# Re-pacing the interleaved side stages around the attention pipeline: a fill rule with a floor and a ceiling, finer router and close pieces, and the value matmuls one unit later

A Trainium2 kernel in Tile, reviewed for correctness before it was run.

## The reference

~~~python
import numpy as np
import jax
import jax.numpy as jnp
def _softmax(x, axis=-1):
    return jax.nn.softmax(x, axis=axis)
def _gelu(x):
    return jax.nn.gelu(x, approximate=True)
def _silu(x):
    return jax.nn.silu(x)
def _sigmoid(x):
    return jax.nn.sigmoid(x)
def _layernorm(x, axis=-1, eps=1e-05):
    m = jnp.mean(x, axis=axis, keepdims=True)
    v = jnp.var(x, axis=axis, keepdims=True)
    return (x - m) / jnp.sqrt(v + eps)
def _scatter_add(tgt, idx, src, axis=0):
    return tgt.at[idx].add(src)
def _segment_sum(src, seg, n):
    return jax.ops.segment_sum(src, seg, n)
kernel_name = 'mk_xattn_ffn_d1_seqx_r4_061976'
def setup_inputs(seed: int=0):
    np.random.seed(seed)
    _w = jnp.asarray
    def _rec_inputs():
        import jax
        import jax.numpy as jnp
        _rk = jax.random.key(seed)
        x = 7.22e-05 + 1 * jax.random.normal(jax.random.fold_in(_rk, 1), (8, 256, 512), jnp.float32)
        _lenS = 256 - jax.random.randint(jax.random.fold_in(_rk, 7), (8,), 0, max(1, 256 // 4) + 1, jnp.int32)
        _lenS2 = 256 - jax.random.randint(jax.random.fold_in(_rk, 8), (8,), 0, max(1, 256 // 4) + 1, jnp.int32)
        _ctx_2048P = jax.random.normal(jax.random.fold_in(_rk, 11), (8, 16, 512), jnp.float32)
        _ctx_2048c = jax.random.dirichlet(jax.random.fold_in(_rk, 511), 0.3 * jnp.ones((16,), jnp.float32), (8, 256))
        _ctx_2048t = jnp.einsum('bsk,bkd->bsd', _ctx_2048c, _ctx_2048P)
        _ctx_2048t = _ctx_2048t * jax.lax.rsqrt(jnp.mean(jnp.square(_ctx_2048t)) + 1e-12) * 0.953939
        ctx_2048 = 4.13588e-05 + 0.999923 * (_ctx_2048t + 0.3 * jax.random.normal(jax.random.fold_in(_rk, 611), (8, 256, 512), jnp.float32))
        return (x, ctx_2048)
    x, ctx_2048 = _rec_inputs()
    def _L0_xattn_setup():
        import jax, jax.numpy as jnp
        import numpy as np
        import math
        EMBED = 512
        HEADS = 32
        GROUPS = 8
        GROUP_HEADS = HEADS // GROUPS
        HEAD_DIM = EMBED // HEADS
        B, S = (4, 256)
        key = jax.random.key(seed)
        ks = jax.random.split(key, 8)
        sc = 0.02
        return {'q': jax.random.normal(ks[0], (B, S, EMBED), jnp.float32), 'k': jax.random.normal(ks[1], (B, S, EMBED), jnp.float32), 'v': jax.random.normal(ks[2], (B, S, EMBED), jnp.float32), 'Wq': jax.random.normal(ks[3], (EMBED, EMBED), jnp.float32) * sc, 'Wk': jax.random.normal(ks[4], (GROUPS * HEAD_DIM, EMBED), jnp.float32) * sc, 'Wv': jax.random.normal(ks[5], (GROUPS * HEAD_DIM, EMBED), jnp.float32) * sc, 'Wfc': jax.random.normal(ks[6], (EMBED, EMBED), jnp.float32) * sc, 'bfc': jnp.zeros((EMBED,), jnp.float32)}
    _L0_xattn_all = _L0_xattn_setup()
    _L0_xattn_in = {k: v for k, v in _L0_xattn_all.items() if k in ('Wq', 'Wk', 'Wv', 'Wfc', 'bfc')}
    del _L0_xattn_all
    def _L0_ffn_setup():
        import jax, jax.numpy as jnp
        import numpy as np
        N_EXPERTS = 8
        TOP_K = 2
        N_GROUP = 4
        TOPK_GROUP = 2
        ROUTED_SCALE = 1.0
        def _group_limited_topk(scores):
            T, N = scores.shape
            E = N // N_GROUP
            group_scores = scores.reshape(T, N_GROUP, E).max(axis=-1)
            _, gidx = jax.lax.top_k(group_scores, TOPK_GROUP)
            gmask = jax.nn.one_hot(gidx, N_GROUP, dtype=scores.dtype).sum(1)
            smask = jnp.repeat(gmask, E, axis=1)
            masked = jnp.where(smask > 0, scores, jnp.zeros((), scores.dtype))
            topk_w, topk_i = jax.lax.top_k(masked, TOP_K)
            return (topk_w, topk_i)
        key = jax.random.key(seed)
        ks = jax.random.split(key, 8)
        B, S, H, F, FS, N = (2, 256, 512, 352, 704, N_EXPERTS)
        std = jnp.float32(0.02)
        return {'hidden_states': jax.random.normal(ks[0], (B, S, H), jnp.float32), 'gate_weight': jax.random.normal(ks[1], (N, H), jnp.float32) * std, 'gate_w': jax.random.normal(ks[2], (N, F, H), jnp.float32) * std, 'up_w': jax.random.normal(ks[3], (N, F, H), jnp.float32) * std, 'down_w': jax.random.normal(ks[4], (N, H, F), jnp.float32) * std, 'sh_gate_w': jax.random.normal(ks[5], (FS, H), jnp.float32) * std, 'sh_up_w': jax.random.normal(ks[6], (FS, H), jnp.float32) * std, 'sh_down_w': jax.random.normal(ks[7], (H, FS), jnp.float32) * std}
    _L0_ffn_all = _L0_ffn_setup()
    _L0_ffn_in = {k: v for k, v in _L0_ffn_all.items() if k in ('gate_weight', 'gate_w', 'up_w', 'down_w', 'sh_gate_w', 'sh_up_w', 'sh_down_w')}
    del _L0_ffn_all
    return {'x': x, 'ctx_2048': ctx_2048, 'L0_xattn_Wq': _L0_xattn_in['Wq'], 'L0_xattn_Wk': _L0_xattn_in['Wk'], 'L0_xattn_Wv': _L0_xattn_in['Wv'], 'L0_xattn_Wfc': _L0_xattn_in['Wfc'], 'L0_xattn_bfc': _L0_xattn_in['bfc'], 'L0_ffn_gate_weight': _L0_ffn_in['gate_weight'], 'L0_ffn_gate_w': _L0_ffn_in['gate_w'], 'L0_ffn_up_w': _L0_ffn_in['up_w'], 'L0_ffn_down_w': _L0_ffn_in['down_w'], 'L0_ffn_sh_gate_w': _L0_ffn_in['sh_gate_w'], 'L0_ffn_sh_up_w': _L0_ffn_in['sh_up_w'], 'L0_ffn_sh_down_w': _L0_ffn_in['sh_down_w']}
def reference(x, ctx_2048, L0_xattn_Wq, L0_xattn_Wk, L0_xattn_Wv, L0_xattn_Wfc, L0_xattn_bfc, L0_ffn_gate_weight, L0_ffn_gate_w, L0_ffn_up_w, L0_ffn_down_w, L0_ffn_sh_gate_w, L0_ffn_sh_up_w, L0_ffn_sh_down_w):
    import jax
    import jax.numpy as jnp
    def _L0_xattn_ref(q, k, v, Wq, Wk, Wv, Wfc, bfc):
        import jax, jax.numpy as jnp
        import numpy as np
        import math
        EMBED = 512
        HEADS = 32
        GROUPS = 8
        GROUP_HEADS = HEADS // GROUPS
        HEAD_DIM = EMBED // HEADS
        B, S = (4, 256)
        N, S_, _ = q.shape
        qh = (q @ Wq.T).reshape(N, S_, HEADS, HEAD_DIM).transpose(0, 2, 1, 3)
        kh = (k @ Wk.T).reshape(N, S_, GROUPS, HEAD_DIM).transpose(0, 2, 1, 3)
        vh = (v @ Wv.T).reshape(N, S_, GROUPS, HEAD_DIM).transpose(0, 2, 1, 3)
        kh = jnp.repeat(kh, GROUP_HEADS, axis=1)
        vh = jnp.repeat(vh, GROUP_HEADS, axis=1)
        score = jnp.einsum('bhqd,bhkd->bhqk', qh, kh) / math.sqrt(HEAD_DIM)
        attn = jax.nn.softmax(score, axis=-1)
        out = jnp.einsum('bhqk,bhkd->bhqd', attn, vh)
        out = out.transpose(0, 2, 1, 3).reshape(N, S_, EMBED)
        return out @ Wfc.T + bfc
    def _L0_ffn_ref(hidden_states, gate_weight, gate_w, up_w, down_w, sh_gate_w, sh_up_w, sh_down_w):
        import jax, jax.numpy as jnp
        import numpy as np
        N_EXPERTS = 8
        TOP_K = 2
        N_GROUP = 4
        TOPK_GROUP = 2
        ROUTED_SCALE = 1.0
        def _group_limited_topk(scores):
            T, N = scores.shape
            E = N // N_GROUP
            group_scores = scores.reshape(T, N_GROUP, E).max(axis=-1)
            _, gidx = jax.lax.top_k(group_scores, TOPK_GROUP)
            gmask = jax.nn.one_hot(gidx, N_GROUP, dtype=scores.dtype).sum(1)
            smask = jnp.repeat(gmask, E, axis=1)
            masked = jnp.where(smask > 0, scores, jnp.zeros((), scores.dtype))
            topk_w, topk_i = jax.lax.top_k(masked, TOP_K)
            return (topk_w, topk_i)
        B, S, H = hidden_states.shape
        h = hidden_states.reshape(-1, H)
        logits = h.astype(jnp.float32) @ gate_weight.astype(jnp.float32).T
        scores = jax.nn.softmax(logits, axis=-1)
        topk_w, topk_i = _group_limited_topk(scores)
        topk_w = (topk_w * ROUTED_SCALE).astype(h.dtype)
        wmat = (jax.nn.one_hot(topk_i, N_EXPERTS, dtype=topk_w.dtype) * topk_w[..., None]).sum(axis=1)
        g = jnp.einsum('th,nfh->ntf', h, gate_w)
        u = jnp.einsum('th,nfh->ntf', h, up_w)
        e = jnp.einsum('ntf,nhf->nth', jax.nn.silu(g) * u, down_w)
        routed = jnp.einsum('nth,tn->th', e, wmat)
        sg = h @ sh_gate_w.T
        su = h @ sh_up_w.T
        shared = jax.nn.silu(sg) * su @ sh_down_w.T
        return (routed + shared).reshape(B, S, H)
    x = x + _L0_xattn_ref(_layernorm(x, axis=-1), ctx_2048, ctx_2048, L0_xattn_Wq, L0_xattn_Wk, L0_xattn_Wv, L0_xattn_Wfc, L0_xattn_bfc)
    x = x + _L0_ffn_ref(_layernorm(x, axis=-1), L0_ffn_gate_weight, L0_ffn_gate_w, L0_ffn_up_w, L0_ffn_down_w, L0_ffn_sh_gate_w, L0_ffn_sh_up_w, L0_ffn_sh_down_w)
    return x
_drawn_inputs = setup_inputs
def setup_inputs(seed=0):
    import zlib
    import numpy as np
    out = dict(_drawn_inputs(seed))
    spreads = {'L0_xattn_bfc': (0.0, 0.1)}
    factors = {'L0_xattn_Wq': 7.54,
     'L0_xattn_Wk': 7.594,
     'L0_ffn_gate_weight': 5.648,
     'L0_ffn_gate_w': 4.899,
     'L0_ffn_up_w': 4.799,
     'L0_ffn_down_w': 4.803,
     'L0_ffn_sh_gate_w': 4.299,
     'L0_ffn_sh_up_w': 4.216,
     'L0_ffn_sh_down_w': 4.208}
    for name, (base, spread) in spreads.items():
        noise = np.random.default_rng([zlib.crc32(name.encode()), seed]).standard_normal(out[name].shape)
        drawn = base * np.exp(spread * noise) if base else spread * noise
        out[name] = jnp.asarray(drawn.astype(out[name].dtype))
    for name, factor in factors.items():
        out[name] = (out[name] * factor).astype(out[name].dtype)
    return out
~~~

## The kernel before

This version passed the check below.

~~~python
from contextlib import ExitStack
import concourse.bass as bass
import concourse.tile as tile
from concourse import mybir
from concourse.masks import make_identity
from concourse._compat import with_exitstack
F32 = mybir.dt.float32
I32 = mybir.dt.int32
ENG = mybir.EngineType
AF = mybir.ActivationFunctionType
ALU = mybir.AluOpType
AX = mybir.AxisListType
P = 128
B, S, D = 8, 256, 512
NT = B * S
NTT = NT // P
NC = D // P
QC = S // P
H, KVH, HD = 32, 8, 16
GH = H // KVH
NG = KVH // 4
KA = HD + 1
N_EXP, F = 8, 352
FS = 704
N_SH = FS // F
FCH = [(0, 128), (128, 128), (256, 96)]
TB = 512
NTB = NT // TB
TOP_K = 2
S_R = NT + P
N_TILE = TOP_K * NT // P - 1 + N_EXP
W = 528
W_ID = D + N_EXP
EPS = 1e-5
PSUM = bass.MemoryType.PSUM
PAUSE = 0.01, False
LAG = 4
UNITS = 8
LEAD = 0.02
@with_exitstack
def xattn_ffn(
    ctx: ExitStack,
    tc: tile.TileContext,
    x: bass.AP,
    ctxT: bass.AP,
    wq: bass.AP,
    wkv: bass.AP,
    wfc: bass.AP,
    bfc: bass.AP,
    wgate: bass.AP,
    wsg: bass.AP,
    wsd: bass.AP,
    wgu: bass.AP,
    wd: bass.AP,
    out: bass.AP,
):
    nc = tc.nc
    ctx.enter_context(tc.manual_schedule(engines={ENG.PE, ENG.Activation, ENG.DVE, ENG.SP}))
    keep = ctx.enter_context(tc.tile_pool(name="keep", bufs=1))
    dram = ctx.enter_context(tc.tile_pool(name="dram", bufs=1, space=bass.MemoryType.DRAM))
    ps_m = ctx.enter_context(tc.tile_pool(name="ps_m", bufs=3, space=PSUM))
    right = ctx.enter_context(ExitStack())
    left = ctx.enter_context(ExitStack())
    ident = keep.tile([P, P], F32, name="ident")
    make_identity(nc, ident)
    t_exp = keep.tile([P, N_TILE], I32, name="t_exp")
    t_row = keep.tile([P, N_TILE], I32, name="t_row")
    t_one = keep.tile([P, N_TILE, N_EXP], F32, name="t_one")
    rows = dram.tile([N_EXP * S_R + P, W], F32, name="rows")
    feed = Shared(right, tc, ps_m, wsg, wsd, out)
    tail = attention(
        left, tc, ps_m, feed, x, ctxT, wq, wkv, wfc, bfc, wgate, out, ident,
        rows, t_exp, t_row, t_one,
    )
    left.close()
    routed(ctx, tc, ps_m, wgu, wd, ident, rows, t_exp, t_row, t_one, out, tail, right)
class Shared:
    TOTAL = (6 * 2 + 2 * 3) * 1.72
    def __init__(self, ph, tc, ps_m, wsg, wsd, out):
        self.nc, self.ps_m, self.wsg, self.wsd, self.out = tc.nc, ps_m, wsg, wsd, out
        wp = ph.enter_context(tc.tile_pool(name="wsh", bufs=1, side="right"))
        self.sums = ph.enter_context(tc.tile_pool(name="sums", bufs=2, side="right"))
        self.act = ph.enter_context(tc.tile_pool(name="act", bufs=1, side="right"))
        self.work = ph.enter_context(tc.tile_pool(name="sg", bufs=2, side="right"))
        self.gu = [
            [wp.tile([P, NC, F], F32, name=f"{n}{e}") for n in ("gate", "up")] for e in range(N_SH)
        ]
        self.down = [wp.tile([P, len(FCH), D], F32, name=f"wsd{e}") for e in range(N_SH)]
        self.hT, self.acc = {}, {}
    def load(self):
        nc = self.nc
        for e in range(N_SH):
            for k in range(2):
                nc.sync.dma_start(self.gu[e][k], self.wsg[e, :, k])
        for e in range(N_SH):
            nc.sync.dma_start(self.down[e], self.wsd[e])
    def pieces(self, b):
        nc, ps_m = self.nc, self.ps_m
        hT = self.hT.pop(b)
        act = self.act.tile([P, N_SH, len(FCH), S], F32, tag="act", name=f"act{b}")
        for e in range(N_SH):
            for fc, (f0, fn) in enumerate(FCH):
                ps = ps_m.tile([P, 2, S], F32, tag="m", name=f"gu{b}_{e}_{fc}")
                for i in range(2):
                    for c in range(NC):
                        nc.tensor.matmul(
                            ps[:fn, i],
                            lhsT=self.gu[e][i][:, c, f0 : f0 + fn],
                            rhs=hT[:, c],
                            start=(c == 0),
                            stop=(c == NC - 1),
                        )
                    if i == 0:
                        yield 1.72, True
                sg = self.work.tile([P, S], F32, tag="sg", name=f"sg{b}_{e}_{fc}")
                nc.scalar.activation(sg[:fn], ps[:fn, 0], AF.Tanh, scale=0.5)
                nc.vector.scalar_tensor_tensor(
                    sg[:fn], sg[:fn], 1.0, ps[:fn, 0], ALU.add, ALU.mult
                )
                nc.vector.scalar_tensor_tensor(
                    act[:fn, e, fc], sg[:fn], 0.5, ps[:fn, 1], ALU.mult, ALU.mult
                )
                yield 1.72, False
        acc = self.acc.pop(b)
        for q in range(QC):
            ps = ps_m.tile([P, D], F32, tag="m", name=f"o{b}_{q}")
            for e in range(N_SH):
                for fc, (_, fn) in enumerate(FCH):
                    nc.tensor.matmul(
                        ps,
                        lhsT=act[:fn, e, fc, q * P : (q + 1) * P],
                        rhs=self.down[e][:fn, fc],
                        start=(e == 0 and fc == 0),
                        stop=(e == N_SH - 1 and fc == len(FCH) - 1),
                    )
                    if (e, fc) in ((0, 1), (1, 0)):
                        yield 1.72, True
            nc.vector.tensor_add(acc[q], ps, acc[q])
            t0 = (b * QC + q) * P
            nc.sync.dma_start(self.out[t0 : t0 + P, :], acc[q])
            yield 1.72, False
class Stage:
    def __init__(self, pieces, total, start, due):
        self.pieces, self.total, self.start, self.due = pieces, total, start, due
        self.cost, self.over, self.open = 0.0, False, False
    def step(self):
        piece = next(self.pieces, None)
        if piece is None:
            self.over, self.open = True, False
            return 0.0
        cost, self.open = piece
        self.cost += cost
        return cost
    def ahead(self, now):
        return self.cost / self.total - (now - self.start) / (self.due - self.start)
class Others:
    def __init__(self):
        self.stages, self.last, self.credit = [], None, 0.0
    def add(self, *stage):
        s = Stage(*stage)
        self.stages.append(s)
        return s
    def step(self, s):
        if self.last and self.last.open:
            s = self.last
        self.credit -= s.step()
        self.last = s
        if s.over:
            self.stages.remove(s)
    def fill(self, now, amount):
        self.credit = min(self.credit, 0.0) + amount
        while self.credit > 0:
            some = [s for s in self.stages if s.start <= now and s.ahead(now) < LEAD]
            if not some:
                break
            some = [s for s in some if s is not self.last] or some
            self.step(min(some, key=lambda s: s.ahead(now)))
    def finish(self, s):
        while not s.over:
            self.step(s)
    def finish_due(self, now):
        for s in [s for s in self.stages if s.due <= now]:
            self.finish(s)
class Copies:
    def __init__(self, nc):
        self.by = {"ACT": nc.scalar.copy, "DVE": nc.vector.tensor_copy}
        self.free = "ACT"
    def __call__(self, dst, src):
        self.by[self.free](dst, src)
def routed(ctx, tc, ps_m, wgu, wd, ident, rows, t_exp, t_row, t_one, out, tail, right):
    nc = tc.nc
    weights = ctx.enter_context(tc.tile_pool(name="weights", bufs=1, reuse_waits="tile"))
    early = ctx.enter_context(tc.tile_pool(name="early", bufs=2, reuse_waits="tile"))
    ps_g = ctx.enter_context(tc.tile_pool(name="ps_g", bufs=2, space=PSUM, reuse_waits="tile"))
    ps_y = ctx.enter_context(tc.tile_pool(name="ps_y", bufs=1, space=PSUM, reuse_waits="tile"))
    wgu_all = weights.tile([P, N_EXP, NC, 2 * F], F32, name="wgu_all")
    wd_all = weights.tile([P, N_EXP, len(FCH), D], F32, name="wd_all")
    because = "worked out on the chip, at most N_EXP - 1 and N_EXP * S_R"
    def value(table, i, engine, top):
        return nc.values_load(
            table[0:1, i : i + 1],
            engines=(engine,),
            min_val=0,
            max_val=top,
            skip_runtime_bounds_check_because=because,
        )
    def up_weights(e):
        nc.sync.dma_start(wgu_all[:, e], wgu[e])
    def down_weights(e):
        nc.sync.dma_start(wd_all[:, e], wd[e])
    xs, xTs, acts, aTs, exps, w1s, ids = {}, {}, {}, {}, {}, {}, {}
    def load(i):
        first = value(t_row, i, ENG.SP, N_EXP * S_R)
        xs[i] = early.tile([P, W], F32, tag="xs", bufs=3, name=f"xs{i}")
        nc.sync.dma_start(xs[i], rows[bass.ds(first, P), :])
    def turn(i):
        row = xs.pop(i)
        ps = ps_m.tile([P, NC, P], F32, tag="m", name=f"rx{i}")
        for c in range(NC):
            nc.tensor.transpose(ps[:, c], row[:, c * P : (c + 1) * P], ident)
        xTs[i] = early.tile([P, NC, P], F32, tag="xT", name=f"rxT{i}")
        nc.scalar.copy(xTs[i], ps)
        wt = early.tile([P, N_EXP], F32, tag="wt", name=f"rw{i}")
        nc.vector.tensor_mul(wt, row[:, D : D + N_EXP], t_one[:, i])
        w1s[i] = early.tile([P, 1], F32, tag="w1", bufs=5, name=f"rw1_{i}")
        nc.vector.tensor_reduce(w1s[i], wt, AX.X, ALU.add)
        ids[i] = early.tile([P, 1], I32, tag="id", bufs=6, name=f"rid{i}")
        nc.vector.tensor_copy(ids[i], row[:, W_ID : W_ID + 1].bitcast(I32))
    def up(i):
        e = exps[i] = value(t_exp, i, ENG.PE, min(i, N_EXP - 1))
        seen = wgu_all[:, : min(i + 1, N_EXP)]
        gu = [ps_g.tile([P, F], F32, tag=f"g{k}", name=f"rg{i}_{k}") for k in range(2)]
        xT = xTs.pop(i)
        for k in range(2):
            for c in range(NC):
                w = seen[:, bass.ds(e, 1), c, k * F : (k + 1) * F]
                nc.tensor.matmul(
                    gu[k],
                    lhsT=xT[:, c],
                    rhs=w.rearrange("p o f -> p (o f)"),
                    start=(c == 0),
                    stop=(c == NC - 1),
                )
        sg = work.tile([P, F], F32, tag="sg", name=f"rsg{i}")
        nc.scalar.activation(sg, gu[0], AF.Silu)
        acts[i] = work.tile([P, F], F32, tag="act", name=f"ract{i}")
        nc.vector.tensor_mul(acts[i], gu[1], sg)
    def turn_act(i):
        a = acts.pop(i)
        ps = ps_m.tile([P, len(FCH), P], F32, tag="m", name=f"ra{i}")
        for fc, (f0, fn) in enumerate(FCH):
            nc.tensor.transpose(ps[:fn, fc], a[:, f0 : f0 + fn], ident)
        aT = aTs[i] = work.tile([P, len(FCH), P], F32, tag="aT", name=f"raT{i}")
        nc.vector.tensor_copy(aT[:, :2], ps[:, :2])
        nc.vector.tensor_copy(aT[: FCH[2][1], 2], ps[: FCH[2][1], 2])
    def down(i):
        e = exps.pop(i)
        seen = wd_all[:, : min(i + 1, N_EXP)]
        o = ps_y.tile([P, D], F32, tag="y", name=f"ro{i}")
        aT = aTs.pop(i)
        for fc, (_, fn) in enumerate(FCH):
            w = seen[:fn, bass.ds(e, 1), fc]
            nc.tensor.matmul(
                o,
                lhsT=aT[:fn, fc],
                rhs=w.rearrange("p o d -> p (o d)"),
                start=(fc == 0),
                stop=(fc == len(FCH) - 1),
            )
        y = work.tile([P, D], F32, tag="y", bufs=3, name=f"ry{i}")
        nc.vector.tensor_scalar(y, o, w1s.pop(i), None, ALU.mult)
        nc.gpsimd.indirect_dma_start(
            out=out,
            out_offset=bass.IndirectOffsetOnAxis(ap=ids.pop(i), axis=0),
            in_=y,
            in_offset=None,
            compute_op=ALU.add,
        )
    up_weights(0)
    up_weights(1)
    for _ in range(2):
        tail.step()
    load(0)
    load(1)
    down_weights(0)
    down_weights(1)
    up_weights(2)
    down_weights(2)
    while tail.cost < 0.8 * tail.total:
        tail.step()
    turn(0)
    while not tail.over:
        tail.step()
    right.close()
    work = ctx.enter_context(
        tc.tile_pool(name="rwork", bufs=2, side="right", reuse_waits="tile")
    )
    for i in range(N_TILE + 2):
        if i + 2 < N_TILE:
            load(i + 2)
        if i + 3 < N_EXP:
            up_weights(i + 3)
            down_weights(i + 3)
        if i + 1 < N_TILE:
            turn(i + 1)
        if i < N_TILE:
            up(i)
        if 0 <= i - 2:
            down(i - 2)
        if 0 <= i - 1 < N_TILE:
            turn_act(i - 1)
def attention(
    ph, tc, ps_m, feed, x, ctxT, wq, wkv, wfc, bfc, wgate, out, ident,
    rows, t_exp, t_row, t_one,
):
    nc = tc.nc
    cp = ph.enter_context(tc.tile_pool(name="aconst", bufs=1))
    p1 = ph.enter_context(tc.tile_pool(name="p1", bufs=1))
    p2 = ph.enter_context(tc.tile_pool(name="p2", bufs=2))
    p3 = ph.enter_context(tc.tile_pool(name="p3", bufs=3))
    small = ph.enter_context(tc.tile_pool(name="small", bufs=2))
    late = ph.enter_context(tc.tile_pool(name="late", bufs=1))
    ps_s = ph.enter_context(tc.tile_pool(name="ps_s", bufs=1, space=PSUM))
    ps_av = ph.enter_context(tc.tile_pool(name="ps_av", bufs=1, space=PSUM))
    nc.scalar.preload_act_table_set("exp_and_others")
    before = late.tile([P, P], F32, name="before")
    ones = late.tile([P, P], F32, name="ones")
    nc.gpsimd.memset(ones, 1.0)
    nc.gpsimd.affine_select(
        out=before,
        in_=ones,
        compare_op=ALU.is_gt,
        fill=0.0,
        base=0,
        pattern=[[1, P]],
        channel_multiplier=-1,
    )
    numbers = late.tile([P, N_EXP + NTT], I32, name="numbers")
    nc.gpsimd.iota(numbers[:, :N_EXP], pattern=[[S_R, N_EXP]], base=0, channel_multiplier=0)
    nc.gpsimd.iota(numbers[:, N_EXP:], pattern=[[P, NTT]], base=0, channel_multiplier=1)
    number_f = late.tile([P, 1], F32, name="number_f")
    nc.vector.tensor_copy(number_f, numbers[:, N_EXP : N_EXP + 1])
    first = late.tile([P, N_EXP], F32, name="first")
    nc.vector.tensor_copy(first, numbers[:, :N_EXP])
    count = late.tile([P, N_EXP], F32, name="count")
    nc.gpsimd.memset(count, 0.0)
    empty = late.tile([P, W], F32, name="empty")
    nc.gpsimd.memset(empty, 0.0)
    nc.gpsimd.iota(
        empty[:, W_ID : W_ID + 1].bitcast(I32), pattern=[[0, 1]], base=NT, channel_multiplier=1
    )
    mhalf = late.tile([P, QC], F32, name="mhalf")
    nc.gpsimd.memset(mhalf, -0.5)
    lower = late.tile([P, N_EXP, N_EXP], F32, name="lower")
    nc.gpsimd.memset(lower, 1.0)
    nc.gpsimd.affine_select(
        out=lower,
        in_=lower,
        compare_op=ALU.is_gt,
        fill=0.0,
        base=0,
        pattern=[[1, N_EXP], [-1, N_EXP]],
        channel_multiplier=0,
    )
    nm = [cp.tile([P, NG, GH, P], F32, name=f"nm{qc}") for qc in range(QC)]
    for t in nm:
        nc.gpsimd.memset(t, 0.0)
    vs = [cp.tile([P, QC, KVH, 32], F32, name=f"v{i}") for i in range(3)]
    for t in vs:
        nc.gpsimd.memset(t, 1.0)
    qtok = [cp.tile([P, NG * GH, 4, 32], F32, name=f"qtok{qc}") for qc in range(QC)]
    for t in qtok:
        nc.gpsimd.memset(t, 0.0)
    ktok = cp.tile([P, QC, KVH, 32], F32, name="ktok")
    nc.gpsimd.memset(ktok, 1.0)
    def load_tiles(pool, b, key, bufs):
        tiles = []
        for q in range(QC):
            t = pool.tile([P, D], F32, tag=f"{key}{q}", bufs=bufs, name=f"{key}{b}_{q}")
            nc.sync.dma_start(t, x[(b * QC + q) * P : (b * QC + q + 1) * P, :])
            tiles.append(t)
        return tiles
    def load_batch(b):
        xt = load_tiles(p2, b, "x", 1)
        cT = p2.tile([P, NC, S], F32, tag="cT", name=f"cT{b}")
        nc.sync.dma_start(cT, ctxT[b])
        return xt, cT
    loaded = {0: load_batch(0)}
    wkv_sb = cp.tile([P, NC, 2 * KVH * HD], F32, name="wkv_sb")
    nc.sync.dma_start(wkv_sb, wkv)
    wq_sb = cp.tile([P, NC, D], F32, name="wq_sb")
    nc.sync.dma_start(wq_sb, wq)
    loaded[1] = load_batch(1)
    bfc_sb = cp.tile([P, D], F32, name="bfc_sb")
    nc.sync.dma_start(bfc_sb, bfc.partition_broadcast(P))
    wg_sb = cp.tile([P, NC, N_EXP], F32, name="wg_sb")
    nc.sync.dma_start(wg_sb, wgate)
    wfc_sb = cp.tile([P, NC, D], F32, name="wfc_sb")
    nc.sync.dma_start(wfc_sb, wfc)
    nc.sync.dma_start(out[NT:, :], empty[:, :D])
    nc.sync.dma_start(rows[N_EXP * S_R :, :], empty)
    def moments(mv, tile_, q, key):
        st = small.tile([P, 6], F32, tag="st", name=f"st{key}_{q}")
        nc.vector.bn_stats(st, tile_)
        nc.vector.bn_aggr(mv[:, q], st)
    def normalised(tiles, mv, b, key, width, bufs):
        rstd = small.tile([P, QC], F32, tag=f"rstd{key}", name=f"rstd{key}{b}")
        nc.vector.tensor_scalar(rstd, mv[:, :, 1], EPS, None, ALU.add)
        nc.gpsimd.tensor_tensor(rstd, rstd, mhalf, ALU.pow)
        normed = []
        for q in range(QC):
            n = small.tile([P, width], F32, tag=f"row{key}", bufs=bufs, name=f"ln{key}{b}_{q}")
            nc.vector.tensor_scalar(
                n[:, :D], tiles[q], mv[:, q, 0:1], rstd[:, q : q + 1], ALU.subtract, ALU.mult
            )
            normed.append(n)
        return normed
    def transposed(row, dst, name):
        ps = ps_m.tile([P, NC, P], F32, tag="m", name=name)
        for c in range(NC):
            nc.tensor.transpose(ps[:, c], row[:, c * P : (c + 1) * P], ident)
        copy(dst, ps)
    copy = Copies(nc)
    qTs, kTs, os_, to_route = {}, {}, {}, {}
    def project(b):
        xt, cT = loaded.pop(b)
        mv = small.tile([P, QC, 2], F32, tag="mva", name=f"mva{b}")
        for q in range(QC):
            moments(mv, xt[q], q, f"a{b}")
        normed = normalised(xt, mv, b, "a", D, 2)
        v = vs[b % 3]
        ps = ps_m.tile([P, QC, 2, KVH, HD], F32, tag="m", name=f"pkv{b}")
        for kc in range(QC):
            for c in range(NC):
                nc.tensor.matmul(
                    ps[:, kc].rearrange("p o g d -> p (o g d)"),
                    lhsT=cT[:, c, kc * P : (kc + 1) * P],
                    rhs=wkv_sb[:, c],
                    start=(c == 0),
                    stop=(c == NC - 1),
                )
            if kc == 0:
                yield 1.72, True
        copy(ktok[:, :, :, 1:KA], ps[:, :, 0])
        copy(v[:, :, :, :HD], ps[:, :, 1])
        yield 1.72, False
        xT = p1.tile([P, NC, S], F32, tag="xT", name=f"xT{b}")
        for q in range(QC):
            transposed(normed[q], xT[:, :, q * P : (q + 1) * P], f"tx{b}_{q}")
            yield 0.44, False
        kT = p3.tile([P, NG, S], F32, tag="kT", name=f"kT{b}")
        kTs[b] = kT
        ps = ps_m.tile([P, NG, S], F32, tag="m", name=f"tk{b}")
        for G in range(NG):
            for kc in range(QC):
                nc.tensor.transpose(
                    ps[:, G, kc * P : (kc + 1) * P],
                    ktok[:, kc, 4 * G : 4 * G + 4].rearrange("p r d -> p (r d)"),
                    ident,
                )
        copy(kT, ps)
        yield 0.44, False
        for qc in range(QC):
            ps = ps_m.tile([P, NG * GH * 4, HD], F32, tag="m", name=f"pq{b}_{qc}")
            for c in range(NC):
                nc.tensor.matmul(
                    ps.rearrange("p h d -> p (h d)"),
                    lhsT=xT[:, c, qc * P : (qc + 1) * P],
                    rhs=wq_sb[:, c],
                    start=(c == 0),
                    stop=(c == NC - 1),
                )
                if c == 1:
                    yield 1.72, True
            to = qtok[qc].rearrange("p g r d -> p (g r) d")
            copy(to[:, :, 1:KA], ps)
            yield 1.72, False
        qT = p3.tile([P, NG, GH, S], F32, tag="qT", bufs=2, name=f"qT{b}")
        qTs[b] = qT
        for qc in range(QC):
            for G in range(NG):
                ps = ps_m.tile([P, GH, P], F32, tag="m", name=f"tq{b}_{qc}_{G}")
                for j in range(GH):
                    nc.tensor.transpose(
                        ps[:, j], qtok[qc][:, G * GH + j].rearrange("p r d -> p (r d)"), ident
                    )
                copy(qT[:, G, :, qc * P : (qc + 1) * P], ps)
                yield 0.44, False
    def unit(k):
        b, k = divmod(k, UNITS)
        G, k = divmod(k, UNITS // NG)
        return b, G, k // QC * 2, k % QC
    def maxima(k):
        b, G, j0, qc = unit(k)
        qT, kT = qTs[b], kTs[b]
        ps = ps_s.tile([P, 4, 2, S], F32, tag="s", name=f"s1_{b}_{G}_{qc}_{j0}")
        for j in range(2):
            for r in range(4):
                band = slice(32 * r, 32 * r + KA)
                nc.tensor.matmul(
                    ps[:, r, j],
                    lhsT=qT[band, G, j0 + j, qc * P : (qc + 1) * P],
                    rhs=kT[band, G],
                    start=True,
                    stop=True,
                )
        to = nm[qc][:, G, j0 : j0 + 2].rearrange("p j (r x) -> p r j x", x=32)
        nc.vector.tensor_reduce(to[:, :, :, 0], ps, AX.X, ALU.max, negate=True)
    def place(k):
        b, G, j0, _ = unit(k)
        ps = ps_m.tile([P, 2, S], F32, tag="m", name=f"tn{b}_{G}_{j0}")
        for j in range(2):
            for qc in range(QC):
                nc.tensor.transpose(ps[:, j, qc * P : (qc + 1) * P], nm[qc][:, G, j0 + j], ident)
        nc.vector.tensor_add(qTs[b][:, G, j0 : j0 + 2], ps, qTs[b][:, G, j0 : j0 + 2])
    def weights(k):
        b, G, j0, kc = unit(k)
        if k % UNITS == 0:
            os_[b] = [
                p2.tile([P, D], F32, tag=f"o{qc}", name=f"o{b}_{qc}") for qc in range(QC)
            ]
        qT, kT = qTs[b], kTs[b]
        ps = ps_s.tile([P, 4, 2, S], F32, tag="s", name=f"s2_{b}_{G}_{kc}_{j0}")
        for r in range(4):
            band = slice(32 * r, 32 * r + KA)
            nc.tensor.matmul(
                ps[:, r],
                lhsT=kT[band, G, kc * P : (kc + 1) * P],
                rhs=qT[band, G, j0 : j0 + 2],
                start=True,
                stop=True,
            )
        ex = p2.tile([P, 4, 2, S], F32, tag="ex", name=f"ex{b}_{G}_{kc}_{j0}")
        nc.scalar.activation(ex, ps, AF.Exp, scale=HD**-0.5)
        return ex
    avs = {}
    def values(k, ex):
        b, G, j0, kc = unit(k)
        if kc == 0:
            avs[k] = ps_av.tile([P, 2, S], F32, tag="av", name=f"av{b}_{G}_{j0}")
        av = avs[k - kc]
        for r in range(4):
            nc.tensor.matmul(
                av[32 * r : 32 * r + 32],
                lhsT=vs[b % 3][:, kc, 4 * G + r],
                rhs=ex[:, r],
                start=(kc == 0),
                stop=(kc == QC - 1),
            )
        if kc == QC - 1:
            sb = avs[k] = p2.tile([P, 2, S], F32, tag="avs", name=f"avs{b}_{G}_{j0}")
            nc.scalar.copy(sb, av)
    def divide(k):
        b, G, j0, _ = unit(k)
        sb = avs.pop(k)
        ps = ps_m.tile([P, QC, 2, 4, 32], F32, tag="m", name=f"to{b}_{G}_{j0}")
        for qc in range(QC):
            for j in range(2):
                nc.tensor.transpose(
                    ps[:, qc, j].rearrange("p r d -> p (r d)"),
                    sb[:, j, qc * P : (qc + 1) * P],
                    ident,
                )
        rec = small.tile([P, QC, 2, 4, 1], F32, tag="rec", name=f"rec{b}_{G}_{j0}")
        nc.vector.reciprocal(rec, ps[:, :, :, :, HD : HD + 1])
        half = D // NG
        for qc in range(QC):
            to = os_[b][qc][:, G * half : (G + 1) * half].rearrange(
                "p (r j d) -> p j r d", r=4, j=GH
            )
            nc.vector.tensor_mul(
                to[:, j0 : j0 + 2],
                ps[:, qc, :, :, :HD],
                rec[:, qc].to_broadcast([P, 2, 4, HD]),
            )
    def close(b):
        acc = feed.acc[b] = load_tiles(feed.sums, b, "acc", 2)
        for q in range(QC):
            nc.gpsimd.tensor_add(acc[q], acc[q], bfc_sb)
        o = os_.pop(b)
        oTs = []
        for qc in range(QC):
            oTs.append(p2.tile([P, NC, P], F32, tag="oT", name=f"oT{b}_{qc}"))
            transposed(o[qc], oTs[qc], f"too{b}_{qc}")
            yield 0.44, False
        mv = small.tile([P, QC, 2], F32, tag="mvf", name=f"mvf{b}")
        for qc in range(QC):
            ps = ps_m.tile([P, D], F32, tag="m", name=f"fc{b}_{qc}")
            for c in range(NC):
                nc.tensor.matmul(
                    ps,
                    lhsT=oTs[qc][:, c],
                    rhs=wfc_sb[:, c],
                    start=(c == 0),
                    stop=(c == NC - 1),
                )
                if c == 1:
                    yield 1.72, True
            nc.vector.tensor_add(acc[qc], ps, acc[qc])
            moments(mv, acc[qc], qc, f"f{b}")
            yield 1.72, False
        n_rows = normalised(acc, mv, b, "f", W, 4)
        for _ in range(2):
            yield PAUSE
        hT = feed.hT[b] = feed.sums.tile([P, NC, S], F32, tag="hT", name=f"hT{b}")
        for qc, n in enumerate(n_rows):
            yield PAUSE
            yield PAUSE
            transposed(n, hT[:, :, qc * P : (qc + 1) * P], f"th{b}_{qc}")
        to_route[b] = hT, n_rows
        yield 0.9, False
    def ranks(s, n, name):
        shape = [P, QC, n, n]
        mine, other = s.unsqueeze(3).to_broadcast(shape), s.unsqueeze(2).to_broadcast(shape)
        gt = small.tile(shape, F32, tag=f"gt{n}", bufs=2, name=f"gt{name}")
        nc.vector.tensor_tensor(gt, other, mine, ALU.is_gt)
        eq = small.tile(shape, F32, tag=f"eq{n}", bufs=2, name=f"eq{name}")
        nc.vector.tensor_tensor(eq, other, mine, ALU.is_equal)
        nc.vector.tensor_mul(eq, eq, lower[:, :n, :n].unsqueeze(1).to_broadcast(shape))
        nc.vector.tensor_add(gt, gt, eq)
        rank = small.tile([P, QC, n], F32, tag=f"rank{n}", bufs=2, name=f"rank{name}")
        nc.vector.tensor_reduce(rank, gt, AX.X, ALU.add)
        return rank
    def router(b):
        hT, n_rows = to_route.pop(b)
        ps = ps_m.tile([P, QC, N_EXP], F32, tag="m", name=f"lg{b}")
        for qc in range(QC):
            for c in range(NC):
                nc.tensor.matmul(
                    ps[:, qc],
                    lhsT=hT[:, c, qc * P : (qc + 1) * P],
                    rhs=wg_sb[:, c],
                    start=(c == 0),
                    stop=(c == NC - 1),
                )
        shape = [P, QC, N_EXP]
        top = small.tile([P, QC, 1], F32, tag="top", name=f"top{b}")
        nc.vector.tensor_reduce(top, ps, AX.X, ALU.max)
        s = small.tile(shape, F32, tag="score", name=f"score{b}")
        nc.vector.tensor_tensor(s, ps, top.to_broadcast(shape), ALU.subtract)
        nc.scalar.activation(s, s, AF.Exp)
        total = small.tile([P, QC, 1], F32, tag="total", name=f"total{b}")
        nc.vector.tensor_reduce(total, s, AX.X, ALU.add)
        nc.vector.reciprocal(total, total)
        nc.vector.tensor_mul(s, s, total.to_broadcast(shape))
        pairs = s.rearrange("p q (g e) -> p q g e", e=2)
        best = small.tile([P, QC, 4], F32, tag="best", name=f"best{b}")
        nc.vector.tensor_reduce(best, pairs, AX.X, ALU.max)
        gr = ranks(best, 4, f"g{b}")
        gm = small.tile([P, QC, 4], F32, tag="gm", name=f"gm{b}")
        nc.vector.tensor_scalar(gm, gr, 2.0, None, ALU.is_lt)
        nc.vector.tensor_mul(pairs, pairs, gm.unsqueeze(3).to_broadcast([P, QC, 4, 2]))
        er = ranks(s, N_EXP, f"e{b}")
        sel = small.tile(shape, F32, tag="sel", name=f"sel{b}")
        nc.vector.tensor_scalar(sel, er, float(TOP_K), None, ALU.is_lt)
        nc.vector.tensor_mul(s, s, sel)
        yield 0.9, False
        for _ in range(3):
            yield PAUSE
        pos = ps_m.tile([P, 2, QC, N_EXP], F32, tag="m", name=f"pos{b}")
        flat = sel.rearrange("p q e -> p (q e)")
        for k, m in enumerate((before, ones)):
            nc.tensor.matmul(
                pos[:, k].rearrange("p q e -> p (q e)"), lhsT=m, rhs=flat, start=True, stop=True
            )
        place = small.tile(shape, F32, tag="place", name=f"place{b}")
        for qc in range(QC):
            nc.vector.tensor_add(place[:, qc], count, first)
            nc.vector.tensor_add(place[:, qc], place[:, qc], pos[:, 0, qc])
            nc.vector.tensor_add(count, count, pos[:, 1, qc])
        for qc in range(QC):
            tt = b * QC + qc
            nc.vector.tensor_copy(n_rows[qc][:, D : D + N_EXP], s[:, qc])
            nc.gpsimd.tensor_copy(
                n_rows[qc][:, W_ID : W_ID + 1].bitcast(I32),
                numbers[:, N_EXP + tt : N_EXP + tt + 1],
            )
            nc.gpsimd.memset(n_rows[qc][:, W_ID + 1 :], 0.0)
        for k in range(TOP_K):
            mine = small.tile(shape, F32, tag="mine", name=f"mine{b}_{k}")
            nc.vector.scalar_tensor_tensor(mine, er, float(k), place, ALU.is_equal, ALU.mult)
            at = small.tile([P, QC, 1], F32, tag="at", name=f"at{b}_{k}")
            nc.vector.tensor_reduce(at, mine, AX.X, ALU.add)
            idx = small.tile([P, QC, 1], I32, tag="idx", bufs=4, name=f"idx{b}_{k}")
            nc.vector.tensor_copy(idx, at)
            for qc in range(QC):
                send(n_rows[qc], idx[:, qc])
        yield 0.9, False
    def send(row, idx):
        dma = nc.gpsimd.indirect_dma_start(
            out=rows,
            out_offset=bass.IndirectOffsetOnAxis(ap=idx, axis=0),
            in_=row,
            in_offset=None,
        ).ins
        tc.declare_no_dep(dma, group="rows", reason="no two of them write the same row")
        tc.add_to_no_dep_group("rows", dma)
    def plan():
        n16 = late.tile([P, NTT], F32, name="n16")
        nc.vector.tensor_copy(n16, numbers[:, N_EXP:])
        nc.vector.tensor_scalar(n16, n16, n16[:, 0:1], None, ALU.subtract)
        behind = late.tile([P, N_EXP], F32, name="behind")
        nc.vector.tensor_add(behind, count, first)
        nc.vector.tensor_scalar(behind, behind, number_f[:, 0:1], None, ALU.add)
        b_idx = late.tile([P, N_EXP, 1], I32, name="b_idx")
        nc.vector.tensor_copy(b_idx[:, :, 0], behind)
        for e in range(N_EXP):
            send(empty, b_idx[:, e])
        shape = [P, N_EXP, NTT]
        more = late.tile(shape, F32, name="more")
        nc.vector.tensor_tensor(
            more,
            count.unsqueeze(2).to_broadcast(shape),
            n16.unsqueeze(1).to_broadcast(shape),
            ALU.is_gt,
        )
        tiles = late.tile([P, N_EXP], F32, name="tiles")
        nc.vector.tensor_reduce(tiles, more, AX.X, ALU.add)
        nc.vector.tensor_scalar(tiles, tiles, 1.0, None, ALU.max)
        shape = [P, N_EXP, N_EXP]
        upto = late.tile(shape, F32, name="upto")
        nc.vector.tensor_mul(upto, lower, tiles.unsqueeze(1).to_broadcast(shape))
        start = late.tile([P, N_EXP], F32, name="start")
        nc.vector.tensor_reduce(start, upto, AX.X, ALU.add)
        end = late.tile([P, N_EXP], F32, name="end")
        nc.vector.tensor_add(end, start, tiles)
        nt_i = late.tile([P, N_TILE], I32, name="nt_i")
        nc.gpsimd.iota(nt_i, pattern=[[1, N_TILE]], base=0, channel_multiplier=0)
        n_t = late.tile([P, N_TILE], F32, name="n_t")
        nc.vector.tensor_copy(n_t, nt_i)
        shape = [P, N_TILE, N_EXP]
        mine = n_t.unsqueeze(2).to_broadcast(shape)
        here = late.tile(shape, F32, name="here")
        nc.vector.tensor_tensor(here, mine, end.unsqueeze(1).to_broadcast(shape), ALU.is_ge)
        e_t = late.tile([P, N_TILE], F32, name="e_t")
        nc.vector.tensor_reduce(e_t, here, AX.X, ALU.add)
        nc.vector.tensor_tensor(t_one, mine, start.unsqueeze(1).to_broadcast(shape), ALU.is_ge)
        nc.vector.tensor_sub(t_one, t_one, here)
        base = late.tile([P, N_EXP], F32, name="base")
        nc.vector.scalar_tensor_tensor(base, start, float(-P), first, ALU.mult, ALU.add)
        nc.vector.tensor_mul(here, t_one, base.unsqueeze(1).to_broadcast(shape))
        row = late.tile([P, N_TILE], F32, name="row")
        nc.vector.tensor_reduce(row, here, AX.X, ALU.add)
        nc.vector.scalar_tensor_tensor(row, n_t, float(P), row, ALU.mult, ALU.add)
        no = late.tile([P, N_TILE], F32, name="no")
        nc.vector.tensor_scalar(no, e_t, N_EXP - 0.5, None, ALU.is_gt)
        rest = late.tile([P, N_TILE], F32, name="rest")
        nc.vector.tensor_scalar(rest, row, -1.0, float(N_EXP * S_R), ALU.mult, ALU.add)
        nc.vector.tensor_mul(rest, rest, no)
        nc.vector.tensor_add(row, row, rest)
        nc.vector.tensor_copy(t_row, row)
        nc.vector.tensor_sub(e_t, e_t, no)
        nc.vector.tensor_copy(t_exp, e_t)
    PROJECT = 6 * 1.72 + 7 * 0.44
    CLOSE = 2 * (0.44 + 2 * 1.72) + 0.9
    ROUTER = 2 * 0.9
    others = Others()
    for _ in project(0):
        pass
    for b in range(1, B):
        others.add(project(b), PROJECT, UNITS * b - 3 * LAG, UNITS * b - LAG)
    for b in range(B - 1):
        end = UNITS * (b + 1)
        others.add(close(b), CLOSE, end + 0.4, end + 3.6)
        rt = others.add(router(b), ROUTER, end + 4, end + 8)
        sh = others.add(feed.pieces(b), feed.TOTAL, end + 5, end + 13)
    amount = 7.6
    n = B * UNITS
    for k in range(-LAG, n):
        if k % UNITS == UNITS - 1 and (k + 17) // UNITS < B:
            b = (k + 17) // UNITS
            loaded[b] = load_batch(b)
        if k == 0:
            feed.load()
        others.finish_due(k)
        copy.free = "ACT"
        if k + LAG < n:
            maxima(k + LAG)
            others.fill(k, 0.6 * amount if k >= 0 else amount)
        copy.free = "DVE"
        if k >= 0:
            ex = weights(k)
        if k + LAG < n and k % QC == QC - 1:
            place(k + LAG)
        if k > 0 and k % QC == 0:
            divide(k - 1)
        if k >= 0:
            others.fill(k + 0.4, 0.4 * amount if k + LAG < n else amount)
            values(k, ex)
    copy.free = "ACT"
    divide(n - 1)
    for cost, _ in close(B - 1):
        others.fill(n + 100, 1.72 if (cost, _) == PAUSE else 0.8)
    others.finish(rt)
    last = Stage(feed.pieces(B - 1), feed.TOTAL, 0, 1)
    for _ in router(B - 1):
        if sh.over:
            last.step()
        else:
            others.fill(n + 100, 1.72)
    plan()
    others.finish(sh)
    return last
def kernel(**inputs):
    import numpy as np
    import concourse.bacc as bacc
    from concourse.bass_utils import run_bass_kernel_spmd
    a = {k: np.asarray(v) for k, v in inputs.items()}
    def chunked(w):
        return w.T.reshape(NC, P, -1).transpose(1, 0, 2)
    def up(w):
        return w.reshape(-1, F, D).transpose(0, 2, 1).reshape(-1, NC, P, F).transpose(0, 2, 1, 3)
    def down(w):
        t = np.zeros((w.shape[0], len(FCH) * P, D), w.dtype)
        t[:, :F] = w
        return t.reshape(-1, len(FCH), P, D).transpose(0, 2, 1, 3)
    arrays = {
        "x": a["x"].reshape(NT, D),
        "ctxT": a["ctx_2048"].transpose(0, 2, 1).reshape(B, NC, P, S).transpose(0, 2, 1, 3),
        "wq": chunked(a["L0_xattn_Wq"])
        .reshape(P, NC, NG, 4, GH, HD)
        .transpose(0, 1, 2, 4, 3, 5)
        .reshape(P, NC, D),
        "wkv": np.concatenate([chunked(a["L0_xattn_Wk"]), chunked(a["L0_xattn_Wv"])], axis=2),
        "wfc": chunked(a["L0_xattn_Wfc"]),
        "bfc": a["L0_xattn_bfc"],
        "wgate": chunked(a["L0_ffn_gate_weight"]),
        "wsg": np.stack([up(a["L0_ffn_sh_gate_w"]), up(a["L0_ffn_sh_up_w"])], axis=2),
        "wsd": down(a["L0_ffn_sh_down_w"].T.reshape(N_SH, F, D)),
        "wgu": np.concatenate([up(a["L0_ffn_gate_w"]), up(a["L0_ffn_up_w"])], axis=3),
        "wd": down(a["L0_ffn_down_w"].transpose(0, 2, 1)),
    }
    arrays = {k: np.ascontiguousarray(v) for k, v in arrays.items()}
    nc = bacc.Bacc("TRN2", target_bir_lowering=False, num_devices=1)
    args = [nc.dram_tensor(k, v.shape, F32, kind="ExternalInput").ap() for k, v in arrays.items()]
    args.append(nc.dram_tensor("y", (NT + P, D), F32, kind="ExternalOutput").ap())
    with tile.TileContext(nc) as tc:
        xattn_ffn(tc, *args)
    r = run_bass_kernel_spmd(nc, [arrays], core_ids=[0])
    return r.results[0]["y"][:NT].reshape(B, S, D)
~~~

## The change

The change keeps the engines evenly fed while projection, closing, routing and shared-expert work are woven between attention units. `fill` now takes a least and a most amount: it always issues some side work so that PE does not wait on the softmax, and issues more only for stages that are behind schedule. `values` trails `weights` by one unit, so PE no longer waits for the exponential just issued. The router and close stages are cut into smaller pieces with pauses, and their time windows are shifted to match.

~~~diff
--- before.py
+++ after.py
@@ -35,9 +35,8 @@
 PSUM = bass.MemoryType.PSUM
 PAUSE = 0.01, False
 LAG = 4
 UNITS = 8
-LEAD = 0.02
 @with_exitstack
 def xattn_ffn(
     ctx: ExitStack,
     tc: tile.TileContext,
@@ -154,28 +153,32 @@
     def ahead(self, now):
         return self.cost / self.total - (now - self.start) / (self.due - self.start)
 class Others:
     def __init__(self):
-        self.stages, self.last, self.credit = [], None, 0.0
+        self.stages, self.last = [], None
     def add(self, *stage):
         s = Stage(*stage)
         self.stages.append(s)
         return s
     def step(self, s):
         if self.last and self.last.open:
             s = self.last
-        self.credit -= s.step()
+        cost = s.step()
         self.last = s
         if s.over:
             self.stages.remove(s)
-    def fill(self, now, amount):
-        self.credit = min(self.credit, 0.0) + amount
-        while self.credit > 0:
-            some = [s for s in self.stages if s.start <= now and s.ahead(now) < LEAD]
+        return cost
+    def fill(self, now, least, most):
+        done = 0.0
+        while done < most:
+            some = [s for s in self.stages if s.start <= now]
+            some = [s for s in some if s is not self.last] or some
             if not some:
                 break
-            some = [s for s in some if s is not self.last] or some
-            self.step(min(some, key=lambda s: s.ahead(now)))
+            s = min(some, key=lambda s: s.ahead(now))
+            if done >= least and s.ahead(now) > 0:
+                break
+            done += self.step(s)
     def finish(self, s):
         while not s.over:
             self.step(s)
     def finish_due(self, now):
@@ -578,8 +581,9 @@
         for q in range(QC):
             nc.gpsimd.tensor_add(acc[q], acc[q], bfc_sb)
         o = os_.pop(b)
         oTs = []
+        yield PAUSE
         for qc in range(QC):
             oTs.append(p2.tile([P, NC, P], F32, tag="oT", name=f"oT{b}_{qc}"))
             transposed(o[qc], oTs[qc], f"too{b}_{qc}")
             yield 0.44, False
@@ -599,9 +603,9 @@
             nc.vector.tensor_add(acc[qc], ps, acc[qc])
             moments(mv, acc[qc], qc, f"f{b}")
             yield 1.72, False
         n_rows = normalised(acc, mv, b, "f", W, 4)
-        for _ in range(2):
+        for _ in range(3):
             yield PAUSE
         hT = feed.hT[b] = feed.sums.tile([P, NC, S], F32, tag="hT", name=f"hT{b}")
         for qc, n in enumerate(n_rows):
             yield PAUSE
@@ -638,25 +642,29 @@
         nc.vector.tensor_reduce(top, ps, AX.X, ALU.max)
         s = small.tile(shape, F32, tag="score", name=f"score{b}")
         nc.vector.tensor_tensor(s, ps, top.to_broadcast(shape), ALU.subtract)
         nc.scalar.activation(s, s, AF.Exp)
+        yield 0.9, False
+        yield PAUSE
         total = small.tile([P, QC, 1], F32, tag="total", name=f"total{b}")
         nc.vector.tensor_reduce(total, s, AX.X, ALU.add)
         nc.vector.reciprocal(total, total)
         nc.vector.tensor_mul(s, s, total.to_broadcast(shape))
         pairs = s.rearrange("p q (g e) -> p q g e", e=2)
         best = small.tile([P, QC, 4], F32, tag="best", name=f"best{b}")
         nc.vector.tensor_reduce(best, pairs, AX.X, ALU.max)
+        yield PAUSE
         gr = ranks(best, 4, f"g{b}")
+        yield PAUSE
         gm = small.tile([P, QC, 4], F32, tag="gm", name=f"gm{b}")
         nc.vector.tensor_scalar(gm, gr, 2.0, None, ALU.is_lt)
         nc.vector.tensor_mul(pairs, pairs, gm.unsqueeze(3).to_broadcast([P, QC, 4, 2]))
+        yield PAUSE
         er = ranks(s, N_EXP, f"e{b}")
         sel = small.tile(shape, F32, tag="sel", name=f"sel{b}")
         nc.vector.tensor_scalar(sel, er, float(TOP_K), None, ALU.is_lt)
         nc.vector.tensor_mul(s, s, sel)
-        yield 0.9, False
-        for _ in range(3):
+        for _ in range(2):
             yield PAUSE
         pos = ps_m.tile([P, 2, QC, N_EXP], F32, tag="m", name=f"pos{b}")
         flat = sel.rearrange("p q e -> p (q e)")
         for k, m in enumerate((before, ones)):
@@ -667,8 +675,9 @@
         for qc in range(QC):
             nc.vector.tensor_add(place[:, qc], count, first)
             nc.vector.tensor_add(place[:, qc], place[:, qc], pos[:, 0, qc])
             nc.vector.tensor_add(count, count, pos[:, 1, qc])
+        yield 0.9, False
         for qc in range(QC):
             tt = b * QC + qc
             nc.vector.tensor_copy(n_rows[qc][:, D : D + N_EXP], s[:, qc])
             nc.gpsimd.tensor_copy(
@@ -684,9 +693,9 @@
             idx = small.tile([P, QC, 1], I32, tag="idx", bufs=4, name=f"idx{b}_{k}")
             nc.vector.tensor_copy(idx, at)
             for qc in range(QC):
                 send(n_rows[qc], idx[:, qc])
-        yield 0.9, False
+            yield PAUSE
     def send(row, idx):
         dma = nc.gpsimd.indirect_dma_start(
             out=rows,
             out_offset=bass.IndirectOffsetOnAxis(ap=idx, axis=0),
@@ -760,13 +769,12 @@
     for b in range(1, B):
         others.add(project(b), PROJECT, UNITS * b - 3 * LAG, UNITS * b - LAG)
     for b in range(B - 1):
         end = UNITS * (b + 1)
-        others.add(close(b), CLOSE, end + 0.4, end + 3.6)
-        rt = others.add(router(b), ROUTER, end + 4, end + 8)
-        sh = others.add(feed.pieces(b), feed.TOTAL, end + 5, end + 13)
-    amount = 7.6
-    n = B * UNITS
+        others.add(close(b), CLOSE, end + 1.4, end + 4.4)
+        rt = others.add(router(b), ROUTER, end + 5, end + 11)
+        sh = others.add(feed.pieces(b), feed.TOTAL, end + 5.5, end + 13.5)
+    n, ex = B * UNITS, {}
     for k in range(-LAG, n):
         if k % UNITS == UNITS - 1 and (k + 17) // UNITS < B:
             b = (k + 17) // UNITS
             loaded[b] = load_batch(b)
@@ -775,30 +783,32 @@
         others.finish_due(k)
         copy.free = "ACT"
         if k + LAG < n:
             maxima(k + LAG)
-            others.fill(k, 0.6 * amount if k >= 0 else amount)
+            others.fill(k, 2.2, 4.6)
         copy.free = "DVE"
         if k >= 0:
-            ex = weights(k)
+            ex[k] = weights(k)
         if k + LAG < n and k % QC == QC - 1:
             place(k + LAG)
-        if k > 0 and k % QC == 0:
-            divide(k - 1)
+        if k > 1 and k % QC == 1:
+            divide(k - 2)
+        if k > 0:
+            values(k - 1, ex.pop(k - 1))
         if k >= 0:
-            others.fill(k + 0.4, 0.4 * amount if k + LAG < n else amount)
-            values(k, ex)
+            others.fill(k + 0.4, 1.0, 3.4 if k + LAG < n else 6.0)
+    values(n - 1, ex.pop(n - 1))
     copy.free = "ACT"
     divide(n - 1)
     for cost, _ in close(B - 1):
-        others.fill(n + 100, 1.72 if (cost, _) == PAUSE else 0.8)
+        others.fill(n + 100, 1.0 if (cost, _) == PAUSE else 0.5, 1.0)
     others.finish(rt)
     last = Stage(feed.pieces(B - 1), feed.TOTAL, 0, 1)
     for _ in router(B - 1):
         if sh.over:
             last.step()
         else:
-            others.fill(n + 100, 1.72)
+            others.fill(n + 100, 1.0, 1.0)
     plan()
     others.finish(sh)
     return last
 def kernel(**inputs):
~~~

## The check

The check is the build for the chip, then a run in the instruction-level simulator with its race detector on. The run must end, and the outputs must be finite and agree with the reference within bounds. The ways it can end:

A. it passes
B. a data race: two accesses to the same memory (SBUF, PSUM or DRAM) that nothing orders, a PSUM bank conflict among them
C. a semaphore race: a wait that different increments can meet, or an increment or clear that is not ordered with a wait and can change what the wait sees
D. deadlock or hang: instructions wait on each other for ever, whether the build finds the cycle, the simulator stops, or the run times out
E. NaN or inf turns up in an output or on the way
F. wrong values: finite, but they differ from the reference by more than the check allows
G. a read of memory that was never written or still holds another tile's data, or an access out of bounds
H. the build refuses the kernel: no space, an operand or instruction that the hardware rules do not allow, or a check of the builder such as low-precision accumulation
I. the chip stops the program with an error

## The review, before the run

Four engines run in the order the code emits, under `manual_schedule(engines={ENG.PE, ENG.Activation, ENG.DVE, ENG.SP})`. A tile must therefore not be first written before the last access of the tile whose slot it needs, if the writer's engine is needed to reach that access.

**Delayed values: safe.**
- `ex` has two slots. `weights(k)` takes the slot of `ex[k-2]`, whose reader `values(k-2)` was emitted at step k-1.
- `divide(k-2)` runs at odd k, after `values(k-2)` filled `avs`.
- `ps_av` has one slot. Its copy out is emitted inside `values`, before the next unit with kc=0.

**Close and router: safe.**
- The last `divide` of batch b is at step end+1, and `close` starts at end+1.4.
- `close` is due at end+4.4, so `finish_due(end+5)` completes it before the router and shared stages can start.
- `lg` and `pos` are consumed before the next yield.
- `rowf` (4), `acc` (2), `hT` (2) and `o` (2) hold at most two batches.

**PSUM: safe by count.** `ps_s` takes 4 banks, `ps_m` 3 and `ps_av` 1, which makes 8.

**Static tiles and kT: safe.** `vs[b % 3]` and `kT` (3 slots) were last used by unit 8b-17. Project(b) starts at 8b-12.

**qT: not safe.** It is allocated with `tag="qT", bufs=2`, so `qT(b)` needs the slot of `qT(b-2)`. The last reader of that tile is `weights(8b-9)`, but project(b) may start at `UNITS * b - 3 * LAG` = 8b-12. Formerly `s.ahead(now) < LEAD` paced the stage. qT is first written after cost 11.64 of 13.4, so at about 8b-5. While a stage is started, the new loop breaks only when `done >= least and s.ahead(now) > 0`, so the floor is issued however far ahead the stage is.

Trace b=2 (start 4, due 12). From k=4 to k=7 it is the only started stage: project(1) is over by 4, close(0) starts at 9.4 and project(3) at 12.
- `fill(4, 2.2, 4.6)`: 1.72 + 1.72, both kv pieces.
- `fill(4.4, 1.0, 3.4)`: 3 × 0.44, which is tx, tx, tk.
- `fill(5, ...)`: 1.72 + 1.72, the first q chunk.
- `fill(5.4, ...)`: 1.72, left open.
- `fill(6, ...)`: 1.72, then 0.44 makes 2.16, still under 2.2, so another 0.44.

The two 0.44 pieces at k=6 are the first `copy(qT[:, G, ...], ps)` calls. `copy.free` is "ACT" there. At that point qT(0) is still to be read by `weights(6)` and `weights(7)`, and qT(1) is live because `maxima(8)` to `maxima(10)` have used it. Both slots are taken.

The waits then close a cycle:
1. ACT's copy into qT(2) waits for the release of qT(0), that is for PE's `weights(7)`.
2. On PE, `maxima(11)` stands before `weights(7)` and writes `ps_s`, which has `bufs=1`. It waits until `s2` of unit 6 has been read.
3. That reader is the `AF.Exp` activation of `weights(6)`. It is an ACT instruction emitted after the copy in step 1.

ACT cannot pass its own blocked copy. The Trainium skill's TensorE page describes the ScalarE queue as strict FIFO and matmuls as kept in program order. Nothing outside the cycle can free the slot. `finish_due` does not help, because it only pushes stages forward. The build's slot scheduling should find this deadlock before anything is simulated.

**Races and values.** Dependencies and semaphores are generated from the emitted order. The arithmetic is unchanged, and each router piece still follows the one that makes its inputs. No new unwritten read appears.

**Least trust:** the floor in `fill` together with the two-slot `qT`.

Chances: A 6%, B 1%, C 1%, D 88%, E 0.5%, F 1%, G 1%, H 1%, I 0.5%.
Forecast: D.

## The result

The version deadlocked.

~~~text
DeadlockException: Deadlock detected!
Tile x4_0_1069 (needed by I-1070, InstDMACopy from kernel.py::383) is waiting for a slot of tag 'x0' of pool 'p2' (bufs=1); all of that tag's slots are held by x3_0_678.
Tile qT2_640 (needed by I-646, InstTensorCopy from kernel.py::192) is waiting for a slot of tag 'qT' of pool 'p3' (bufs=2); all of that tag's slots are held by qT0_235, qT1_369.
Tile tq2_1_1_672 (needed by I-673, InstMatmult from kernel.py::487) is waiting for a slot of tag 'm' of pool 'ps_m' (bufs=3); all of that tag's slots are held by tq2_0_0_641, tq2_0_1_647, tq2_1_0_666.
If the tiles on a line above must be live at the same time, raise bufs= for their tag or give some of them another tag.
  line 847, in kernel: with tile.TileContext(nc) as tc:
~~~

## The repair

A later version passed the same check. Against the failing version:

~~~diff
--- before.py
+++ after.py
@@ -478,7 +478,7 @@
             to = qtok[qc].rearrange("p g r d -> p (g r) d")
             copy(to[:, :, 1:KA], ps)
             yield 1.72, False
-        qT = p3.tile([P, NG, GH, S], F32, tag="qT", bufs=2, name=f"qT{b}")
+        qT = p3.tile([P, NG, GH, S], F32, tag="qT", name=f"qT{b}")
         qTs[b] = qT
         for qc in range(QC):
             for G in range(NG):
~~~

## Why

The fault is the new `fill` rule together with `qT = p3.tile([P, NG, GH, S], F32, tag="qT", bufs=2, name=f"qT{b}")`. With two slots, qT(2) needs the slot of qT(0), whose last reader is `weights(7)`.

The old rule admitted a stage only while `s.ahead(now) < LEAD`. The qT pieces of project(2) follow cost 11.64 of 13.4. From a start of 4 over a window of 8, `fill` could not issue them before now = 10.79 or so, hence not before trip k=11, after `weights(7)`.

While a stage is started, the new loop stops short of `most` only on `if done >= least and s.ahead(now) > 0`, so the floor is issued however far ahead the stage is. Project(2) is the only started stage from k=4 to k=8. Its thirteen pieces go out thus:
- k=4: two, then three.
- k=5: two, then one.
- k=6: `fill(6, ...)` issues the last q half and the first two qT pieces.
- k=6: `fill(6.4, ...)` issues the other two qT pieces.

The printed numbers agree, taking one number per tile or instruction:
- Tile 640 is qT2 and 641 is tq2_0_0. Four transposes follow, and the copy is I-646.
- Tile 647, four transposes and a copy end at 652.
- `weights(6)` takes 653 to 659.
- `values(5)` takes 660 to 665.
- tq2_1_0 is 666, as printed. tq2_1_1 is 672, and its first transpose is I-673.
- x3_0 is 678, the load at k=7.

In code order, qT0 and qT1 come first. Then come I-646 and I-673 at k=6, then `weights(7)` at k=7. The cycle is:
1. I-646 is the first write of qT2. It waits for qT0's slot, hence for `weights(7)`.
2. `weights(7)` stands on PE behind I-673.
3. I-673 waits for a slot of tag "m". Its three holders, tq2_0_0, tq2_0_1 and tq2_1_0, are freed only by their copies into qT2.
4. The first of those copies is I-646.

These are the second and third `Tile` lines of the message. The first `Tile` line concerns x3_0, loaded at k=7, and x4_0, loaded at k=15. x4_0 waits for x3_0, whose readers in project(3), started at k=12, come after the jam. By the code it is a consequence.

The repair drops `bufs=2`, so qT takes the three slots of `p3`. qT(b) then replaces qT(b-3), last read by `weights(8b-17)`, while project(b) cannot start before 8b-12. No early issue inside that window can reach a live qT tile, so this cures the cycle and does not merely silence the check. The price is 8 KiB more per partition, and the passing run shows that it fits.

The repaired version still has the new `fill`, the later `values`, the finer router and close pieces, `bufs=1` for x and three "m" slots. None of them fails this check once qT has its third slot.

By the code, more "m" slots alone would not help (not run). The 8 PSUM banks are already taken, and even with room for more PE would go on to `maxima(11)`, whose `ps_s` slot waits for the `AF.Exp` of unit 6, which stands behind I-646 on ACT.

The message names no engine for I-646. `copy.free = "ACT"` before `others.fill(k, 2.2, 4.6)` puts it on ACT. Whether the old `LEAD` pacing with two slots would also pass with the other edits is not settled (not run).

## On a chip

The build raised the exception, so no program from this version reaches a chip. If the same waits were emitted, the engines would stop there too: the Trainium skill's page "Debugging Trainium Hangs" lists an unsatisfiable set of dependencies as a cause of hangs, and its TensorE page describes matmuls as kept in program order, so `weights(7)` cannot pass the blocked I-673. That a chip would hang here was not run.

## The review in hindsight

The review named the right tile, trip and rule. The deciding step was setting the last reader `weights(8b-9)` against the start 8b-12, then summing piece costs until the 0.44 copies fell at k=6.

The closing of the cycle is not the one the build met. The review lets PE run on to `maxima(11)` and wait there for `ps_s`. It stopped counting at `fill(6, ...)` and left out `fill(6.4, 1.0, 3.4)`, which issues two more qT pieces. With three uncopied tq tiles, the fourth finds no slot of tag "m", so PE stands at I-673 before it reaches `maxima(11)`.

"PSUM: safe by count" counted banks only. It did not ask which "m" tiles stay held while their copies are blocked. The `ps_s` path is a second way for the same wait to close, so the letter does not change.

## What to carry to other kernels

When a scheduler's pacing rule is loosened, find the earliest trip at which each stage can now first write a rotating tile, and compare it with the last access to the tile `bufs` allocations earlier. A slot count that was enough under the old pacing may have rested on that pacing alone. Size the tag so that the stage's start time, not its pace, keeps the write behind that last access. Once a copy out is blocked, count the source tiles of the shared PSUM tag as held as well.
